# A change to a kernel

A Trainium2 kernel in raw Bass. Each change is traced through the code before it is run; then its result is given, and at the end why.

## The inputs

From the reference program:

~~~python
kernel_name = 'mk_macaron_d2_jaxref_r8_1c71b8'
~~~

The reference program's inputs, by name, type and shape:

~~~text
L0_attn_x: float32 [4, 512, 128]
L0_attn_wq: float32 [128, 128]
L0_attn_bq: float32 [128]
L0_attn_wk: float32 [128, 128]
L0_attn_bk: float32 [128]
L0_attn_wv: float32 [128, 128]
L0_attn_bv: float32 [128]
L0_attn_wo: float32 [128, 128]
L0_attn_bo: float32 [128]
L0_attn_rot_cos: float32 [512, 4]
L0_attn_rot_sin: float32 [512, 4]
L0_ffn_k0: bool [256, 512]
L0_ffn_k1: bool [512, 512]
L0_ffn_k2: bool [512, 128]
L0_ffn_s0: float32 []
L0_ffn_s1: float32 []
L0_ffn_s2: float32 []
L1_attn_W_write: float32 [128, 128]
L1_attn_W_read: float32 [128, 128]
L1_attn_W_beta: float32 [8, 128]
L1_attn_decay: float32 [8]
L1_ffn_Wqkv: float32 [6, 128, 3072]
L1_ffn_q_scale: float32 [6, 64]
L1_ffn_k_scale: float32 [6, 64]
L1_ffn_Wo: float32 [6, 1024, 128]
L1_ffn_ln_g: float32 [6, 128]
L1_ffn_ln_b: float32 [6, 128]
L1_ffn_W1: float32 [6, 128, 682]
L1_ffn_b1: float32 [6, 682]
L1_ffn_W2: float32 [6, 341, 128]
L1_ffn_b2: float32 [6, 128]
~~~

## The kernel

This version passes the check below. Parts that the changes do not touch are left out, as marked.

~~~python
from contextlib import ExitStack
import numpy as np
import concourse.bass as bass
from concourse import mybir
P = 128
F32 = mybir.dt.float32
BF16 = mybir.dt.bfloat16
U8 = mybir.dt.uint8
I32 = mybir.dt.int32
ALU = mybir.AluOpType
ACT = mybir.ActivationFunctionType
AXX = mybir.AxisListType.X
BATCH, SEQ, DIM = 4, 512, 128
TOKENS = BATCH * SEQ
TILES = SEQ // P
PER = BATCH * TILES
EPS = 1e-5
DEPTH, HEADS, DH, WIN = 6, 16, 64, 32
INNER = HEADS * DH
# ... lines 20 to 25 left out
FFB = -(-FF // P)
VEC = 3 + 2 * FFB
MASKED = -3.0e38
ROOT_BITS, NEWTONS = 0x5F3759DF, 3
# ... lines 30 to 36 left out
NORMS = 2 * HEADS + TILES
# ... lines 38 to 51 left out
class Step:
    def __init__(self, run, i, k):
        self.k, self.run, self.i = k, run, i
        self.T, self.A, self.B, self.C, self.D = [self.tile(age) for age in range(5)]
        self.chain, self.chain_before = self.chain_at(k), self.chain_at(k - 1)
        self.y, self.cen, self.bc, self.gate, self.up, self.down = [self.rows(at) for at in range(7, 13)]
# ... lines 58 to 77 left out
    def bias(self):
# ... lines 79 to 91 left out
def spread(ap, axis, shape):
    return ap.unsqueeze(axis).broadcast_to(shape)
class Semaphores:
    def __init__(self, nc, ctx, stage):
        self.nc, self.ctx, self.stage, self.held = nc, ctx, stage, {}
    def __call__(self, name):
        if name not in self.held:
            self.held[name] = self.ctx.enter_context(self.nc.semaphore(f"{self.stage}_{name}"))
        return self.held[name]
def windowed_layers(nc, run, sem, Z, consts, dram):
    tag = f"w{run}"
    ident, ident_b, mask = consts["ident"], consts["ident_b"], consts["mask"]
    centre, mean_col = consts["centre"], consts["mean_col"]
    N0, M0, L0 = run * TOTAL, run * DEPTH * BATCH, run * DEPTH
    ctx = ExitStack()
    with ctx:
        def sb(name, shape, dt=F32):
            return ctx.enter_context(nc.sbuf_tensor(f"{tag}_{name}", shape, dt))
        def ps(name, shape):
            return ctx.enter_context(nc.psum_tensor(f"{tag}_{name}", shape, F32))
        w_qk = sb("w_qk", [P, 2, 2 * INNER])
        w_vT = sb("w_vT", [P, PAIRS, DIM])
        w_o = sb("w_o", [P, PAIRS, DIM])
        w_vo = sb("w_vo", [P, 2, 2, PAIRS, DIM])
        w_1 = sb("w_1", [P, 2, 2 * FFB, P])
        w_2 = sb("w_2", [P, 2, FFB, DIM])
        vec = sb("vec", [P, 2, VEC])
        b_h = sb("b_h", [P, 2, 2 * FFB])
        qk_scale = sb("qk_scale", [P, 2, DEPTH, DH])
        rot = sb("rot", [P, 2, 2, TILES, DH])
        rot_l = sb("rot_l", [P, 2, 2, 2, TILES, DH])
        squares = sb("squares", [P, 2, INNER])
        turned = sb("turned", [P, 2, 2, INNER])
        sumsq = sb("sumsq", [P, NORMS])
# ... lines 126 to 132 stand in the diff
        qT = sb("qT", [P, PAIRS, P])
        kT = sb("kT", [P, PAIRS, HALO + SEQ])
        x_tok = sb("x_tok", [P, TILES, 2, DIM])
        probs = sb("probs", [P, HEADS, KEYS])
        neg_max = sb("neg_max", [P, HEADS])
        row_sum = sb("row_sum", [P, HEADS])
# ... lines 139 to 141 left out
        warm = sb("warm", [P, 1])
# ... lines 143 to 145 left out
        w_in = [sem("w_in_even"), sem("w_in_odd")]
        wvo_in, tab_in, edged, cleared = sem("wvo_in"), sem("tab_in"), sem("edged"), sem("cleared")
        w2_in = [sem("w2_in_even"), sem("w2_in_odd")]
        pe_q, pe_k, pe_tq, pe_tk, pe_s = sem("pe_q"), sem("pe_k"), sem("pe_tq"), sem("pe_tk"), sem("pe_s")
        pe_xt, pe_px, pe_y, pe_m = sem("pe_xt"), sem("pe_px"), sem("pe_y"), sem("pe_m")
        pe_cen, pe_var, pe_bc, pe_gate = sem("pe_cen"), sem("pe_var"), sem("pe_bc"), sem("pe_gate")
        pe_up, pe_down, pe_bias = sem("pe_up"), sem("pe_down"), sem("pe_bias")
# ... lines 153 to 160 stand in the diff
        pool_rot, pool_add, pool_newton, pool_inv, pool_qk, pool_p, pool_rstd = [
            sem(s) for s in ("pool_rot", "pool_add", "pool_newton", "pool_inv", "pool_qk", "pool_p", "pool_rstd")]
        ps_qk = ps("ps_qk", [P, 2, 512])
        ps_w = ps("ps_w", [P, 4, 512])
        ps_t, ps_s = ps_w[:, 0:2, :], ps_w[:, 2:4, :]
        ps_y = ps("ps_y", [P, 512])
# ... lines 167 to 169 left out
        block = ctx.enter_context(nc.Block())
        @block.sync
        def _(sp):
            def load_qk(l):
                sp.dma_start(w_qk[:, l % 2, :], dram["w_qk"][l]).then_inc(w_in[l % 2], 16)
            def load_vo(l):
                sp.dma_start(flat(w_vT[:]), dram["w_vT"][l]).then_inc(wvo_in, 16)
                sp.dma_start(flat(w_o[:]), dram["w_o"][l]).then_inc(wvo_in, 16)
            def load_feed_forward(l):
                sp.dma_start(flat(w_1[:, l % 2]), dram["w_1"][l]).then_inc(w2_in[l % 2], 16)
                sp.dma_start(flat(w_2[:, l % 2]), dram["w_2"][l]).then_inc(w2_in[l % 2], 16)
                sp.dma_start(vec[:, l % 2, :], dram["vec"][l]).then_inc(w2_in[l % 2], 16)
            load_qk(0)
            sp.dma_start(rot[:].rearrange("p a b t d -> p (a b t d)"), dram["rot"]).then_inc(tab_in, 16)
            sp.dma_start(qk_scale[:].rearrange("p a l d -> p (a l d)"), dram["qk_scale"]).then_inc(tab_in, 16)
            load_vo(0)
            load_feed_forward(0)
            load_qk(1)
            load_feed_forward(1)
            sp.wait_ge(pe_m, 4 * L0 + 4)
            load_vo(1)
            for l in range(2, DEPTH):
                sp.wait_ge(pe_m, 4 * (L0 + l))
                load_vo(l)
                sp.wait_ge(pe_k, N0 + PER * (l - 1))
                load_qk(l)
                sp.wait_ge(dve_z, M0 + BATCH * (l - 1))
                load_feed_forward(l)
        @block.tensor
        def _(pe):
            def project(T, which, done):
                for c in range(2):
                    cols = slice(which * INNER + c * 512, which * INNER + (c + 1) * 512)
                    last = nc.tensor.matmul(ps_qk[:, c, :], Z[:, T.col:T.col + P], w_qk[:, T.parity, cols],
                                            start=True, stop=True)
                last.then_inc(done, 1)
            def turn(B, which, done):
                for p in range(PAIRS):
                    last = nc.tensor.transpose(ps_t[:, p // 4, (p % 4) * P:(p % 4 + 1) * P],
                                               qk[:, B.odd, which, p * P:(p + 1) * P], ident[:])
# ... lines 210 to 280 left out
            def place_1(s):
# ... lines 282 to 293 left out
                if s.cen:
# ... lines 295 to 298 left out
                    pe.wait_ge(dve_y, s.cen.m + 1)
                    nc.tensor.matmul(ps_f[:], centre[:], Z[:, s.cen.col:s.cen.col + SEQ], start=True,
                                     stop=True).then_inc(pe_cen, 1)
# ... lines 302 to 307 left out
            def place_2(s):
# ... lines 309 to 313 left out
                if s.cen:
                    pe.wait_ge(act_cen, s.cen.m + 1)
# ... lines 316 to 318 left out
                    last.then_inc(pe_var, 1)
# ... lines 320 to 323 left out
            def place_3(s):
                if s.B and s.k % TILES == 0:
                    if s.cen:
                        pe.wait_ge(dve_var, s.cen.m + 1)
# ... lines 328 to 354 left out
            def step(s):
                T, A, B, C, D = s.T, s.A, s.B, s.C, s.D
                if T:
# ... lines 358 to 361 left out
                    if A:
                        pe.wait_ge(dve_turn, T.n * 2)
# ... lines 364 to 385 left out
                if T:
                    pe.wait_ge(dve_turn, T.n * 2 + 1)
# ... lines 388 to 407 left out
        def _(act):
            def square(T, which, done):
                act.wait_ge(done, T.n + 1)
                if T.k:
                    act.wait_ge(dve_ss, T.n * 2 + (which - 1))
                nc.scalar.activation(squares[:, which, :], flat(ps_qk[:]), ACT.Square).then_inc(act_sq, 1)
# ... lines 414 to 424 left out
            def gate(f, i):
# ... lines 426 to 428 left out
                nc.scalar.activation(hid[:, i, :], ps_f[:], ACT.Identity,
                                     bias=b_h[:, f.parity, FFB + i:FFB + i + 1]).then_inc(act_gate, 1)
            def step(s):
                T, B, C, D = s.T, s.B, s.C, s.D
# ... lines 433 to 457 left out
                if s.cen:
                    f = s.cen
                    act.wait_ge(pe_cen, f.m + 1)
                    nc.scalar.activation(xn_sq[:], ps_f[:], ACT.Square)
# ... lines 462 to 464 left out
                if T:
                    square(T, 1, pe_k)
# ... lines 467 to 477 left out
                if s.up:
                    nc.scalar.activation(warm[:], c_1_5[:, 0:1], ACT.Exp)
# ... lines 480 to 483 left out
            walk(act, run, step)
        @block.vector
        def _(dve):
            lower, upper = slice(0, 64), slice(64, P)
            nc.vector.memset(Z[:, 0:EDGE], 0.0)
            nc.vector.memset(Z[:, EDGE + BATCH * SPAN:], 0.0)
# ... lines 490 to 495 stand in the diff
                dve.wait_ge(act_sq, T.n * 2 + which + 1)
                if T.k:
                    dve.wait_ge(pool_add, T.n * 2 + (which - 1))
                cos = spread(rot_l[:, T.parity, which, 0, T.t, :], 1, [P, HEADS, DH])
                nc.vector.tensor_tensor(turned[:, which, 0, :].rearrange("p (h d) -> p h d", d=DH),
                                        flat(ps_qk[:]).rearrange("p (h d) -> p h d", d=DH), cos, ALU.mult)
# ... lines 502 to 504 left out
                nc.vector.tensor_tensor(turned[:, which, 1, :].rearrange("p (h two d) -> p h two d", two=2, d=HALF),
                                        swapped, sin, ALU.mult).then_inc(dve_turn, 1)
            def sum_squares(T, which):
                nc.vector.reduce_sum(sumsq[:, which * HEADS:(which + 1) * HEADS], squares[:, which, :]
                                     .rearrange("p (h d) -> p h d", d=DH), AXX).then_inc(dve_ss, 1)
# ... lines 510 to 513 left out
            def hidden(f, i):
# ... lines 515 to 517 left out
                nc.vector.scalar_tensor_tensor(hid[:, i, :], ps_f[:], b_h[:, f.parity, i:i + 1], hid[:, i, :],
                                               ALU.add, ALU.mult).then_inc(dve_hid, 1)
            def step(s):
                T, A, B, C, D = s.T, s.A, s.B, s.C, s.D
                if C:
# ... lines 523 to 527 left out
                    nc.vector.reciprocal(row_inv[:], row_sum[:]).then_inc(dve_inv, 1)
# ... lines 529 to 532 left out
                if s.down:
                    f = s.down
                    dve.wait_ge(pe_down, f.m + 1)
                    for half, at in ((lower, f.col), (upper, f.col + 1)):
                        rows = Z[half, at:at + SEQ]
                        last = nc.vector.scalar_tensor_tensor(rows, ps_f[half, :], vec[half, f.parity, VEC - 1:VEC], rows,
                                                              ALU.add, ALU.add)
                    last.then_inc(dve_z, 1)
                if C:
                    dve.wait_ge(pool_p, C.n + 1)
                    if D:
                        dve.wait_ge(pe_px, D.n + 1)
# ... lines 545 to 550 stand in the diff
                if s.bias():
                    layer, parity = s.bias()
                    dve.wait_ge(pe_bias, layer + 1)
                    nc.vector.tensor_tensor(b_h[:, parity, :], ps_f[:, 0:2 * FFB], vec[:, parity, 2:2 + 2 * FFB],
                                            ALU.add).then_inc(dve_bias, 1)
                if T:
                    rotate(T, 1)
                if s.up:
                    hidden(s.up, 1)
                if s.cen:
                    f = s.cen
                    dve.wait_ge(pe_var, f.m + 1)
                    nc.vector.tensor_scalar(sumsq[:, 2 * HEADS:NORMS], ps_f[:, 0:TILES], EPS, None,
                                            ALU.add).then_inc(dve_var, 1)
                if T:
                    sum_squares(T, 1)
                if s.chain is not None:
                    if T:
                        dve.wait_ge(dve_ss, T.n * 2 + 2)
                    if s.cen:
# ... lines 571 to 584 stand in the diff
                if B:
                    if C:
                        dve.wait_ge(dve_pt, C.n + 1)
                    dve.wait_ge(dve_max, B.n + 1)
                    by_half = lambda ap: ap.rearrange("p (h c) k -> p h c k", h=2)
                    nc.vector.tensor_tensor(probs[:].rearrange("p (c h) k -> p h c k", h=2), by_half(ps_heads),
                                            by_half(spread(neg_max[:], 2, [P, HEADS, KEYS])),
                                            ALU.add).then_inc(dve_sub, 1)
# ... lines 593 to 596 left out
                if s.y:
                    f = s.y
                    dve.wait_ge(pe_y, D.n + 1)
                    for half, at in ((lower, f.col), (upper, f.col + 1)):
                        rows = Z[half, at:at + SEQ]
                        last = nc.vector.tensor_tensor(rows, ps_y[half, :], rows, ALU.add)
# ... lines 603 to 605 left out
        @block.gpsimd
        def _(pool):
            def fold_scale(layer, parity):
                for which in range(2):
                    scale = qk_scale[:, which, bass.ds(layer, 1), :].rearrange("p a d -> p (a d)")
                    nc.gpsimd.tensor_tensor(rot_l[:, parity, which, 0, :, :], rot[:, which, 0, :, :],
                                            spread(scale, 1, [P, TILES, DH]), ALU.mult)
                    for d in range(2):
                        here = slice(d * HALF, (d + 1) * HALF)
                        there = slice((1 - d) * HALF, (2 - d) * HALF)
                        last = nc.gpsimd.tensor_tensor(rot_l[:, parity, which, 1, :, here], rot[:, which, 1, :, here],
                                                       spread(scale[:, there], 1, [P, TILES, HALF]), ALU.mult)
                last.then_inc(pool_rot, 1)
            def add(T, B, which, turned_out):
                pool.wait_ge(dve_turn, T.n * 2 + which + 1)
                if B:
                    pool.wait_ge(turned_out, B.n + 1)
                nc.gpsimd.tensor_tensor(qk[:, T.odd, which, :], turned[:, which, 0, :], turned[:, which, 1, :],
                                        ALU.add).then_inc(pool_add, 1)
            def invert_roots(chain, bc):
                pool.wait_ge(dve_guess, chain + 1)
                y = bits[:].bitcast(F32)
                for k in range(NEWTONS):
                    at = chain * (4 * NEWTONS - 1) + 4 * k
# ... lines 630 to 633 left out
                    nc.gpsimd.tensor_tensor(newton[:], newton[:], halved[:], ALU.mult).then_inc(pool_newton, 1)
                    pool.wait_ge(pool_newton, at + 2)
                    nc.gpsimd.tensor_tensor(newton[:], newton[:], c_1_5[:], ALU.add).then_inc(pool_newton, 1)
# ... lines 637 to 644 left out
                pool.wait_ge(pool_inv, chain + 1)
            def normalise(A, which):
                pool.wait_ge(pool_add, A.n * 2 + which + 1)
                heads = qk[:, A.odd, which, :].rearrange("p (h d) -> p h d", d=DH)
                inv = inv_norm[:, which * HEADS:(which + 1) * HEADS]
                nc.gpsimd.tensor_tensor(heads, heads, spread(inv, 2, [P, HEADS, DH]), ALU.mult).then_inc(pool_qk, 1)
            def step(s):
                T, A, B, C = s.T, s.A, s.B, s.C
                if s.chain_before is not None:
                    invert_roots(s.chain_before, s.bc)
                if C:
                    pool.wait_ge(dve_inv, C.n + 1)
# ... lines 657 to 669 left out
            nc.gpsimd.memset(c_1_5[:], 1.5)
# ... lines 671 to 673 left out
def rotary_tables():
# ... lines 675 to 678 left out
    base = ((half + 0.4 * DH) / (1.4 * DH)).astype(np.float64)
    scale = base[None, :] ** ((t[:, None] - SEQ // 2) / (WIN // 2)).astype(np.float64)
# ... lines 681 to 683 left out
    for s in (8.0 * scale, 1.0 / scale):
# ... lines 685 to 694 left out
def layer_weights(i, depth=DEPTH):
    A = lambda n: np.asarray(i[f"L1_ffn_{n}"])[:depth]
    w_qkv = A("Wqkv")
    out = {"w_qk": w_qkv[:, :, :2 * INNER],
           "w_vT": w_qkv[:, :, 2 * INNER:].transpose(0, 2, 1).reshape(depth, PAIRS, P, DIM).transpose(0, 2, 1, 3),
           "w_o": A("Wo").reshape(depth, PAIRS, P, DIM).transpose(0, 2, 1, 3)}
    w1 = np.zeros((depth, P, 2, FFB * P), np.float32)
    w1[:, :, 0, :FF], w1[:, :, 1, :FF] = A("W1")[:, :, :FF], A("W1")[:, :, FF:]
    w2 = np.zeros((depth, FFB * P, DIM), np.float32)
# ... lines 704 to 706 left out
    cols = [A("ln_g")[:, :, None], A("ln_b")[:, :, None], b1.reshape(depth, 2 * FFB, P).transpose(0, 2, 1),
            A("b2")[:, :, None]]
    out.update(w_1=w1, w_2=w2.reshape(depth, FFB, P, DIM).transpose(0, 2, 1, 3), vec=np.concatenate(cols, -1))
    scales = np.stack([A("q_scale"), A("k_scale")]).reshape(1, -1)
    out["qk_scale"] = np.broadcast_to(scales, (P, scales.shape[1]))
    return {k: np.ascontiguousarray(v.reshape(v.shape[:2] + (-1,)) if v.ndim > 2 else v) for k, v in out.items()}
H0, D0 = 16, 8
GROUPS = DIM // D0
TOK = SEQ // H0
QUADS = 4
J0 = H0 // QUADS
KB = SEQ // P
FF0 = 512
# ... lines 720 to 779 stand in the diff
    with ExitStack() as ctx:
        def sb(name, shape, dt=F32):
            return ctx.enter_context(nc.sbuf_tensor(f"{tag}_{name}", shape, dt))
        h0, h1 = sb("h0", [P, 2, BLK, SEQ]), sb("h1", [P, 2, BLK, SEQ])
        ps = ctx.enter_context(nc.psum_tensor(f"{tag}_ps", [P, 8, SEQ], F32))
        diff, ready, ready_1 = sem("diff"), sem("ready"), sem("ready_1")
        pe_0, pe_1, pe_2, act_0, act_1, dve_x = [sem(n) for n in ("pe_0", "pe_1", "pe_2", "act_0", "act_1", "dve_x")]
        block = ctx.enter_context(nc.Block())
        @block.tensor
        def _(pe):
            def first(c):
                n = run * BATCH + c
                for m in range(BLK):
                    if c:
                        pe.wait_ge(act_0, BLK * (n - 1) + m + 1)
                    nc.tensor.matmul(ps[:, m, :], w0[:, m * P:(m + 1) * P], xn[:, c * SEQ:(c + 1) * SEQ],
                                     start=True, stop=True).then_inc(pe_0, 1)
            pe.wait_ge(ready, 3)
            first(0)
            pe.wait_ge(ready_1, 2)
            for c in range(BATCH):
                n = run * BATCH + c
                pe.wait_ge(act_0, BLK * (n + 1))
                for m in range(BLK):
                    if BLK * c + m >= 2:
                        pe.wait_ge(act_1, BLK * n + m - 1)
                    for k in range(BLK):
                        last = nc.tensor.matmul(ps[:, 4 + m % 2, :], w1[:, k, m * P:(m + 1) * P], h0[:, c % 2, k, :],
                                                start=k == 0, stop=k == BLK - 1)
                    last.then_inc(pe_1, 1)
                if c + 1 < BATCH:
                    first(c + 1)
                pe.wait_ge(act_1, BLK * (n + 1))
                if c >= 2:
                    pe.wait_ge(dve_x, n - 1)
                for k in range(BLK):
                    last = nc.tensor.matmul(ps[:, 6 + c % 2, :], w2[:, k, :], h1[:, c % 2, k, :],
                                            start=k == 0, stop=k == BLK - 1)
                last.then_inc(pe_2, 1)
        @block.scalar
        def _(act):
            def first_out(c):
                n = run * BATCH + c
                for m in range(BLK):
                    act.wait_ge(pe_0, BLK * n + m + 1)
                    nc.scalar.activation(h0[:, c % 2, m, :], ps[:, m, :], ACT.Relu, scale=s_use[:, 0:1]).then_inc(act_0, 1)
            act.wait_ge(ready, 3)
            first_out(0)
            for c in range(BATCH):
                n = run * BATCH + c
                for m in range(BLK):
                    act.wait_ge(pe_1, BLK * n + m + 1)
                    nc.scalar.activation(h1[:, c % 2, m, :], ps[:, 4 + m % 2, :], ACT.Relu,
                                         scale=s_use[:, 1:2]).then_inc(act_1, 1)
                if c + 1 < BATCH:
                    first_out(c + 1)
        @block.vector
        def _(dve):
            if run == 0:
                k0, k1, k2, s_in = [signs[n] for n in ("k0", "k1", "k2", "s")]
                dve.wait_ge(signs["loaded"], 4 * 16)
                nc.vector.tensor_tensor(w0[:], k0[:, 0, :], k0[:, 1, :], ALU.subtract).then_inc(diff, 1)
                nc.vector.tensor_scalar(s_use[:, 0:2], s_in[:, 0:2], 2.0, None, ALU.mult).then_inc(ready, 1)
                nc.vector.tensor_scalar(s_use[:, 2:3], s_in[:, 2:3], 0.5, None, ALU.mult).then_inc(ready, 1)
                dve.wait_ge(diff, 1)
                nc.vector.tensor_scalar(w0[:], w0[:], 2.0, None, ALU.mult).then_inc(ready, 1)
                nc.vector.tensor_scalar(w1[:], k1[:], 2.0, -1.0, ALU.mult, ALU.add).then_inc(ready_1, 1)
                nc.vector.tensor_scalar(w2[:], k2[:], 2.0, -1.0, ALU.mult, ALU.add).then_inc(ready_1, 1)
            if prepare:
                prepare(dve)
            dve.wait_ge(ready, 3)
            for c in range(BATCH):
                n = run * BATCH + c
                cols = XT[:, c * SEQ:(c + 1) * SEQ]
                dve.wait_ge(pe_2, n + 1)
                nc.vector.scalar_tensor_tensor(cols, ps[:, 6 + c % 2, :], s_use[:, 2:3], cols,
                                               ALU.mult, ALU.add).then_inc(dve_x, 1)
            dve.wait_ge(dve_x, run * BATCH + BATCH)
def sign_tensors(sb):
    return dict(k0=sb("f_k0", [P, 2, FF0], U8), k1=sb("f_k1", [P, BLK, FF0], U8), k2=sb("f_k2", [P, BLK, DIM], U8),
                s=sb("f_s", [P, 3]), w0=sb("f_w0", [P, FF0]), w1=sb("f_w1", [P, BLK, FF0]), w2=sb("f_w2", [P, BLK, DIM]),
                s_use=sb("f_s_use", [P, 3]))
# ... lines 862 to 868 left out
    last = (J0 - 1) * QPAIRS
# ... lines 870 to 878 left out
    return dict(w_in=sb("m_w_in", [P, 2, DIM]), cs=sb("m_cs", [P, 2, D0 // 2]), b_in=sb("m_b_in", [P, 2, 2 * GROUPS]),
                turn=sb("m_turn", [P, 4]), w_v=sb("m_w_v", [P, DIM]), b_v=sb("m_b_v", [P, 1]), w_o=sb("m_w_o", [P, DIM]),
                b_o=sb("m_b_o", [P, 1]), w_r=sb("m_w_r", [P, 2, GROUPS, 32]), b_r=sb("m_b_r", [P, 2, GROUPS]),
                prod=sb("m_prod", [P, 4, 2 * GROUPS, D0 // 2]), shifted=sb("m_shifted", [P, 2 * GROUPS]))
def mixed_prepare(nc, sem, mixed):
    w_in, cs, w_r, b_r, prod, turn = [mixed[n] for n in ("w_in", "cs", "w_r", "b_r", "prod", "turn")]
    products, rotated, biased, ready = [sem(n) for n in ("products", "rotated", "biased", "prepared")]
    def on_vector(dve):
# ... lines 887 to 890 left out
        shape = [P, 2 * GROUPS, D0 // 2]
# ... lines 892 to 897 left out
        nc.vector.tensor_tensor(out[:, :, :, 0], prod[:, 0, :, :], prod[:, 1, :, :], ALU.subtract).then_inc(rotated, 1)
        nc.vector.tensor_tensor(out[:, :, :, 1], prod[:, 2, :, :], prod[:, 3, :, :], ALU.add).then_inc(rotated, 1)
        nc.vector.tensor_scalar(mixed["shifted"][:], mixed["b_in"][:, 1, :], turn[:, 1:2], None, ALU.mult).then_inc(rotated, 1)
        dve.wait_ge(rotated, 3)
        nc.vector.scalar_tensor_tensor(b_r[:].rearrange("p a g -> p (a g)"), mixed["b_in"][:, 0, :], turn[:, 0:1],
                                       mixed["shifted"][:], ALU.mult, ALU.add).then_inc(biased, 1)
        root = 1.0 / float(np.sqrt(D0))
        nc.vector.tensor_scalar(w_r[:, 0, :, :], w_r[:, 0, :, :], root, None, ALU.mult).then_inc(ready, 1)
        dve.wait_ge(biased, 1)
        nc.vector.tensor_scalar(b_r[:, 0, :], b_r[:, 0, :], root, None, ALU.mult).then_inc(ready, 1)
        nc.vector.tensor_scalar(b_r[:, 1, :], b_r[:, 1, :], turn[:, 3:4], None, ALU.add).then_inc(ready, 1)
        dve.wait_ge(ready, 3)
    return on_vector
def mixed_attention(nc, tag, XT, xn, consts, mixed):
    ident = consts["ident"]
    w_v, b_v, w_o, b_o, w_r, b_r = [mixed[n] for n in ("w_v", "b_v", "w_o", "b_o", "w_r", "b_r")]
    with ExitStack() as ctx:
        def sb(name, shape, dt=F32):
            return ctx.enter_context(nc.sbuf_tensor(f"{tag}_{name}", shape, dt))
        def sem(name):
            return ctx.enter_context(nc.semaphore(f"{tag}_{name}"))
# ... lines 919 to 926 left out
        inv = sb("inv", [P, KB, QUADS])
        o_tok = sb("o_tok", [P, KB, J0, QUADS, D0])
        o_rows = sb("o_rows", [P, SEQ])
        ps = ctx.enter_context(nc.psum_tensor(f"{tag}_ps", [P, 8, SEQ], F32))
        cleared = sem("cleared")
        pe_p, act_p, pe_v, dve_v, dve_vt = [sem(n) for n in ("pe_p", "act_p", "pe_v", "dve_v", "dve_vt")]
        pe_ring, dve_ring, pe_st, act_e = [sem(n) for n in ("pe_ring", "dve_ring", "pe_st", "act_e")]
        pe_o, act_o, dve_r = [sem(n) for n in ("pe_o", "act_o", "dve_r")]
        block = ctx.enter_context(nc.Block())
# ... lines 936 to 942 left out
        def _(pe):
# ... lines 944 to 969 left out
            for s in range(MIX_STEPS):
# ... lines 971 to 991 left out
                if 0 <= m < UNITS * KB:
# ... lines 993 to 998 left out
                    for r in range(QUADS):
                        k = 2 * m + (1 if r < 2 else 0)
                        last = nc.tensor.matmul(ps[32 * r:32 * r + D0 + 1, O_BANK, queries],
                                                V[:, u // J0, QUADS * (u % J0) + r, a, :], pT[:, k % 6, r % 2, queries],
                                                start=a == 0 and half == 0, stop=a == KB - 1,
                                                skip_group_check=True)
# ... lines 1005 to 1029 left out
        def _(act):
            for n in range(2 * GROUPS):
                act.wait_ge(pe_p, n + 1)
                which, g = n // GROUPS, n % GROUPS
                nc.scalar.activation((QT, KT)[which][:, :, g, :], ps[:, n % 4, :].rearrange("p (a t) -> p a t", t=TOK),
                                     ACT.Identity, bias=b_r[:, which, g:g + 1]).then_inc(act_p, 1)
            for k in range(PAIR_STEPS + 3):
                if k < PAIR_STEPS:
                    act.wait_ge(pe_st, k + 1)
                    if k >= 6:
                        act.wait_ge(pe_o, k // 2 - 2)
                    nc.scalar.activation(pT[:, k % 6].rearrange("p a q -> p (a q)"),
                                         ps[:, ST_BANK + 2 * (k % 2):ST_BANK + 2 * (k % 2) + 2, :].rearrange("p a q -> p (a q)"),
                                         ACT.Exp).then_inc(act_e, 1)
                u, at = divmod(k - QPAIRS - 2, QPAIRS)
                if at == 0 and 0 <= u < UNITS:
                    act.wait_ge(pe_o, KB * (u + 1))
                    if u >= 2:
                        act.wait_ge(pe_ring, ring_turn(u - 2) + 1)
                    nc.scalar.activation(oT[:, u % 2, :], ps[:, O_BANK, :], ACT.Copy).then_inc(act_o, 1)
        @block.vector
        def _(dve):
# ... lines 1052 to 1062 left out
            for s in range(MIX_STEPS):
# ... lines 1064 to 1097 left out
                if at == 0 and 0 <= u < UNITS and u % J0 == J0 - 1:
                    dve.wait_ge(pe_ring, n + 1)
                    cols = XT[:, u // J0 * SEQ:(u // J0 + 1) * SEQ].rearrange("p (t g) -> p g t", g=GROUPS)
# ... lines 1101 to 1105 left out
        def _(pool):
            nc.gpsimd.memset(neg_max[:], 0.0).then_inc(cleared, 1)
def mixed_weights(i):
    A = lambda n: np.asarray(i[f"L0_attn_{n}"])
# ... lines 1110 to 1124 left out
def sign_weights(i):
    A = lambda n: np.asarray(i[f"L0_ffn_{n}"])
# ... lines 1127 to 1173 left out
def delta_weights(i):
    A = lambda n: np.asarray(i[f"L1_attn_{n}"])
# ... lines 1176 to 1187 left out
def delta_memory(nc, tag, XT, xn, consts, weights):
    ident = consts["ident"]
    d_w, d_tab, fetched = weights
    with ExitStack() as ctx:
        def sb(name, shape, dt=F32):
            return ctx.enter_context(nc.sbuf_tensor(f"{tag}_{name}", shape, dt))
        def sem(name):
            return ctx.enter_context(nc.semaphore(f"{tag}_{name}"))
        tab, at = {}, 0
        for name, cols in TAB.items():
# ... lines 1198 to 1221 left out
        M_T = sb("M_T", [P, 2, HQ, 2, TILES, CH])
        sq = M_T[:].rearrange("p k h q t j -> p (k h q t j)")[:, 0:TOKENS]
# ... lines 1224 to 1227 left out
        X = sb("X", [P, TILES, HD, SUB])
        XTs = sb("XTs", [P, 2, SEQ])
        U = sb("U", [P, TILES, HD * DD + DD])
        S = sb("S", [P, 2, 2, HQ, SUB])
        kv = sb("kv", [P, 2, HQ * DD])
        oT = sb("oT", [P, 2, SEQ])
        ps = ctx.enter_context(nc.psum_tensor(f"{tag}_ps", [P, 8, 512], F32))
        mk = lambda names: [sem(n) for n in names.split()]
        cleared, pe_x, act_sq, dve_sum, act_root, dve_norm, dve_rk = mk("cleared pe_x act_sq dve_sum act_root dve_norm dve_rk")
# ... lines 1237 to 1242 left out
        block = ctx.enter_context(nc.Block())
# ... lines 1244 to 1249 left out
        def _(pe):
# ... lines 1251 to 1330 left out
            def coupling(b, t, q):
                for hr in range(HQ):
                    h = q * HQ + hr
                    for c in range(2):
                        src, dst = group(2 * c), group(2 * c + 1)
# ... lines 1336 to 1402 left out
            def state_step(b, n):
# ... lines 1404 to 1415 left out
                for q in range(2):
                    for hr in range(HQ):
                        g = group(hr)
                        last = nc.tensor.matmul(ps[g, 6, q * CH:(q + 1) * CH], S[g, n % 2, q, hr, :],
                                                wkbT[g, q, b, n * CH:(n + 1) * CH], start=True, stop=True,
                                                skip_group_check=True)
# ... lines 1422 to 1521 left out
        def _(act):
# ... lines 1523 to 1591 left out
        def _(dve):
# ... lines 1593 to 1625 left out
            nc.vector.tensor_scalar(total[:], e_total, tab["keep"][:, 0:1], tab["keep"][:, 1:2], ALU.mult,
                                    ALU.add).then_inc(dve_tab, 1)
# ... lines 1628 to 1664 left out
            def next_state(b, n):
# ... lines 1666 to 1677 left out
                nc.vector.tensor_tensor(oT[:, :, n * CH:(n + 1) * CH], oT[:, :, n * CH:(n + 1) * CH],
                                        ps[:, 7, 0:2 * CH].rearrange("p (q t) -> p q t", q=2), ALU.add).then_inc(dve_o, 1)
            def add_output(b):
                dve.wait_ge(pe_y, b + 1)
                dve.wait_ge(pool_xn, b + 1)
                cols = slice(b * SEQ, (b + 1) * SEQ)
                nc.vector.tensor_tensor(XT[:, cols], XT[:, cols], ps[:, 4, :], ALU.add).then_inc(dve_y, 1)
# ... lines 1685 to 1708 left out
            def levels(b):
# ... lines 1710 to 1715 left out
                for l in range(NL):
                    for k in range(4):
                        if k == 3:
                            dve.wait_ge(pe_ring, ring_use(b, f"W{l}") + 1)
                            nc.vector.tensor_tensor(V[:].rearrange("p r g q t j -> p (r g q t) j"),
                                                    pair(b, f"W{l}").rearrange("p (m j) -> p m j", j=SUB),
                                                    spread(tab["ident32"], 1, [P, 2 * 2 * 2 * TILES, SUB]),
                                                    ALU.add).then_inc(dve_v, 1)
# ... lines 1724 to 1743 left out
            for b in range(BATCH):
# ... lines 1745 to 1754 left out
                for c in range(2):
                    g = group(2 * c + 1)
                    nc.vector.tensor_tensor(Y[g].rearrange("p t h j -> p (t h j)"), pair(b, "Y2")[g],
                                            R[g, b * TILES:(b + 1) * TILES].rearrange("p t h j -> p (t h j)"),
                                            ALU.add).then_inc(dve_y2, 1)
# ... lines 1760 to 1770 left out
        def _(pool):
# ... lines 1772 to 1791 left out
            def unit_diagonal(b):
                pool.wait_ge(dve_t0, 2 * b + 2)
                M = T[:].rearrange("p h q t j -> p (h q t) j")
                nc.gpsimd.tensor_tensor(M, M, spread(tab["ident32"], 1, [P, HQ * 2 * TILES, SUB]), ALU.add).then_inc(pool_t, 1)
# ... lines 1796 to 1804 left out
            for b in range(BATCH):
# ... lines 1806 to 1814 left out
                if b == 0:
                    scale_writes(3)
                    for k in range(BATCH):
                        cols = slice(k * SEQ, (k + 1) * SEQ)
                        nc.gpsimd.tensor_tensor(XT[:, cols], XT[:, cols], xn[:, cols], ALU.add).then_inc(pool_xn, 1)
                decay_reads(b)
def half_sum(nc, run, added, XT, ZT, fetch=()):
    with nc.Block() as block:
        @block.sync
        def _(sp):
            for dst, src, fetched in fetch:
                sp.dma_start(dst[:], src).then_inc(fetched, 16)
        @block.vector
        def _(dve):
            for half, at in ((slice(0, 64), EDGE), (slice(64, P), EDGE + 1)):
                x = XT[half, :].rearrange("p (b t) -> p b t", b=BATCH)
                z = ZT[half, at:at + BATCH * SPAN].rearrange("p (b t) -> p b t", b=BATCH)[:, :, 0:SEQ]
                nc.vector.scalar_tensor_tensor(x, z, 0.5, x, ALU.mult, ALU.add).then_inc(added, 1)
            dve.wait_ge(added, 2 * run + 2)
def build(nc, dram, out):
    with ExitStack() as ctx:
# ... lines 1836 to 1842 stand in the diff
        loaded, ready, stored, added, fetched = [
            ctx.enter_context(nc.semaphore(n)) for n in ("loaded", "ready", "stored", "added", "fetched")]
        norm_sems, sign_sems, window_sems, mixed_sems = [
            Semaphores(nc, ctx, s) for s in ("norm", "sign", "window", "mixed")]
        front = ExitStack()
        front_sb = lambda name, shape, dt=F32: front.enter_context(nc.sbuf_tensor(name, shape, dt))
        signs, mixed = sign_tensors(front_sb), mixed_tensors(front_sb)
        signs["loaded"], mixed["loaded"] = sign_sems("loaded"), mixed_sems("loaded")
        with nc.Block() as block:
            @block.sync
            def _(sp):
                sp.dma_start(XT[:], dram["x"]).then_inc(loaded, 16)
                sp.dma_start(ident[:], dram["ident"]).then_inc(loaded, 16)
                sp.dma_start(mask_in[:].rearrange("p a k -> p (a k)"), dram["mask"]).then_inc(loaded, 16)
                for name in ("k0", "k1", "k2"):
                    sp.dma_start(signs[name][:].rearrange("p a b -> p (a b)"), dram[name]).then_inc(signs["loaded"], 16)
                sp.dma_start(signs["s"][:], dram["s"]).then_inc(signs["loaded"], 16)
                for name in ("w_in", "cs", "b_in"):
                    sp.dma_start(mixed[name][:].rearrange("p a b -> p (a b)"), dram[name]).then_inc(mixed["loaded"], 16)
                for name, given in (("turn", "turn"), ("w_v", "w_v"), ("b_v", "b_v"), ("w_o", "a_w_o"), ("b_o", "b_o")):
# ... lines 1863 to 1869 stand in the diff
                dve.wait_ge(loaded, 3 * 16)
                nc.vector.tensor_copy(ident_b[:], ident[:]).then_inc(ready, 1)
# ... lines 1872 to 1879 stand in the diff
        layer_norm(nc, 1, norm_sems, XT, ZT, consts)
        mixed_attention(nc, "a0", XT, ZT, consts, mixed)
        layer_norm(nc, 2, norm_sems, XT, ZT, consts)
        sign_ffn(nc, 1, sign_sems, XT, ZT, signs)
        front.close()
        layer_norm(nc, 3, norm_sems, XT, ZT, consts, shifted=True)
        windowed_layers(nc, 0, window_sems, ZT, consts, dram)
        d_w, d_tab = [sb(n, [P, dram[n].shape[1]]) for n in ("d_w", "d_tab")]
        half_sum(nc, 0, added, XT, ZT, ((d_w, dram["d_w"], fetched), (d_tab, dram["d_tab"], fetched)))
        layer_norm(nc, 4, norm_sems, XT, ZT, consts)
        delta_memory(nc, "a1", XT, ZT, consts, (d_w, d_tab, fetched))
        layer_norm(nc, 5, norm_sems, XT, ZT, consts, shifted=True)
        windowed_layers(nc, 1, window_sems, ZT, consts, dram)
        half_sum(nc, 1, added, XT, ZT)
        with nc.Block() as block:
            @block.sync
            def _(sp):
                sp.dma_start(out, XT[:]).then_inc(stored, 16)
                sp.wait_ge(stored, 16)
def kernel(**inputs):
    import concourse.bacc as bacc
    from concourse.bass_utils import run_bass_kernel_spmd as run
    arrays = {"x": np.ascontiguousarray(np.asarray(inputs["L0_attn_x"]).reshape(TOKENS, DIM).T),
              "ident": np.eye(P, dtype=np.float32), "mask": window_mask(), "rot": rotary_tables()}
# ... lines 1904 to 1906 left out
    dram = {name: nc.dram_tensor(f"in_{name}", a.shape, mybir.dt.from_np(a.dtype), kind="ExternalInput").ap()
            for name, a in arrays.items()}
    out = nc.dram_tensor("out", (DIM, TOKENS), F32, kind="ExternalOutput").ap()
    build(nc, dram, out)
    result = run(nc, [{f"in_{name}": a for name, a in arrays.items()}], core_ids=[0]).results[0]["out"]
    return np.ascontiguousarray(result.T).reshape(BATCH, SEQ, DIM)
~~~

## The check

Each version is built for the chip and then run in the instruction-level simulator with its race detector on. The run must end, and the outputs must be finite and agree with the reference within bounds. A version can fail by a data race, a semaphore race, a deadlock, NaN or inf, wrong values, a read of memory that it has not written, or a refusal by the build. The simulator fills memory that was never written with NaN and refuses most reads of bytes that still belong to an earlier tile.

## Change 1, to the kernel above

~~~diff
--- before.py
+++ after.py
@@ -126,7 +126,7 @@
         bits = sb("bits", [P, NORMS], I32)
         newton = sb("newton", [P, NORMS])
         halved = sb("halved", [P, NORMS])
-        c_1_5 = sb("c_1_5", [P, NORMS])
+        c_1_5, c_zero, c_seed = sb("c_1_5", [P, NORMS]), sb("c_zero", [P, NORMS]), sb("c_seed", [P, NORMS])
         inv_norm = sb("inv_norm", [P, NORMS])
         rstd = sb("rstd", [P, TILES])
         qk = sb("qk", [P, 2, 2, INNER])
@@ -153,8 +153,7 @@
         act_sq, act_tq, act_tk, act_xt = sem("act_sq"), sem("act_tq"), sem("act_tk"), sem("act_xt")
         act_px, act_exp, act_m = sem("act_px"), sem("act_exp"), sem("act_m")
         act_cen, act_gate, act_gelu = sem("act_cen"), sem("act_gate"), sem("act_gelu")
-        dve_turn, dve_ss, dve_floor, dve_shift, dve_guess = [
-            sem(s) for s in ("dve_turn", "dve_ss", "dve_floor", "dve_shift", "dve_guess")]
+        dve_turn, dve_ss, dve_floor, dve_guess = [sem(s) for s in ("dve_turn", "dve_ss", "dve_floor", "dve_guess")]
         dve_max, dve_sub, dve_sum, dve_inv, dve_pt = sem("dve_max"), sem("dve_sub"), sem("dve_sum"), sem("dve_inv"), sem("dve_pt")
         dve_y, dve_var, dve_xn, dve_hid, dve_z, dve_bias = [
             sem(s) for s in ("dve_y", "dve_var", "dve_xn", "dve_hid", "dve_z", "dve_bias")]
@@ -490,6 +489,8 @@
             ends = Z[:, EDGE:EDGE + BATCH * SPAN].rearrange("p (b t) -> p b t", b=BATCH)
             nc.vector.memset(ends[lower, :, SEQ:SPAN], 0.0)
             nc.vector.memset(ends[upper, :, 0:1], 0.0)
+            nc.vector.memset(c_zero[:], 0.0)
+            nc.vector.memset(c_seed[:], float(ROOT_BITS))
             nc.vector.memset(sumsq[:], 1.0).then_inc(edged, 1)
             dve.wait_ge(edged, run + 1)
             def rotate(T, which):
@@ -545,6 +546,8 @@
                     nc.vector.transpose(pT[:].rearrange("p a h q -> p h a q"),
                                         probs[:].rearrange("p h (a k) -> p h a k", a=2)).then_inc(dve_pt, 1)
                 if T:
+                    if s.chain_before is not None:
+                        dve.wait_ge(dve_guess, s.chain_before + 1)
                     sum_squares(T, 0)
                 if s.up:
                     hidden(s.up, 0)
@@ -571,14 +574,11 @@
                         dve.wait_ge(dve_var, s.cen.m + 1)
                     if s.k:
                         dve.wait_ge(pool_inv, s.chain)
-                    nc.vector.tensor_scalar(halved[:], sumsq[:], 1e-24, -0.5, ALU.max, ALU.mult)
-                    nc.vector.tensor_scalar_max(sumsq[:], sumsq[:], 1e-24).then_inc(dve_floor, 1)
+                    nc.vector.scalar_tensor_tensor(sumsq[:], sumsq[:], 1e-24, sumsq[:], ALU.max, ALU.max).then_inc(dve_floor, 1)
                     dve.wait_ge(dve_floor, s.chain + 1)
-                    nc.vector.tensor_scalar(bits[:], sumsq[:].bitcast(I32), 1, None,
-                                            ALU.logical_shift_right).then_inc(dve_shift, 1)
-                    dve.wait_ge(dve_shift, s.chain + 1)
-                    nc.vector.tensor_scalar(bits[:], bits[:], -1.0, float(ROOT_BITS),
-                                            ALU.mult, ALU.add).then_inc(dve_guess, 1)
+                    nc.vector.scalar_tensor_tensor(bits[:], sumsq[:].bitcast(I32), -0.5, c_seed[:], ALU.mult, ALU.add)
+                    nc.vector.scalar_tensor_tensor(halved[:], sumsq[:], -0.5, c_zero[:], ALU.mult,
+                                                   ALU.add).then_inc(dve_guess, 1)
                 if B:
                     dve.wait_ge(pe_s, B.n + 1)
                     nc.vector.tensor_reduce(neg_max[:], ps_heads, AXX, ALU.max, negate=True).then_inc(dve_max, 1)
@@ -720,60 +720,87 @@
 BLK = FF0 // P
 def layer_norm(nc, run, sem, src, dst, consts, shifted=False):
     tag, base = f"n{run}", run * BATCH
-    mean_w, eps = consts["mean_w"], consts["eps"]
-    quad = P // BATCH
+    ident, centre, mean_col, eps = consts["ident"], consts["centre"], consts["mean_col"], consts["eps"]
     with ExitStack() as ctx:
-        std = ctx.enter_context(nc.sbuf_tensor(f"{tag}_std", [P, SEQ], F32))
-        sel = ctx.enter_context(nc.sbuf_tensor(f"{tag}_sel", [P, BATCH, P], F32))
-        sq = ctx.enter_context(nc.sbuf_tensor(f"{tag}_sq", [P, BATCH, SEQ], F32))
-        ps = ctx.enter_context(nc.psum_tensor(f"{tag}_ps", [P, 5, SEQ], F32))
-        cen = ctx.enter_context(nc.sbuf_tensor(f"{tag}_cen", [P, TOKENS], F32)) if shifted else dst
-        mean_s, cen_s, sq_s, var_s, std_s, inv_s, sel_s, rep_s, out_s = [
-            sem(n) for n in ("mean", "cen", "sq", "var", "std", "inv", "sel", "rep", "out")]
+        def sb(name, shape):
+            return ctx.enter_context(nc.sbuf_tensor(f"{tag}_{name}", shape, F32))
+        std, inv, warm, sq = sb("std", [P, BATCH, TILES]), sb("inv", [P, BATCH, TILES]), sb("warm", [P, 1]), sb("sq", [P, BATCH, SEQ])
+        ps = ctx.enter_context(nc.psum_tensor(f"{tag}_ps", [P, BATCH, SEQ], F32))
+        ps_v = ctx.enter_context(nc.psum_tensor(f"{tag}_ps_v", [P, BATCH, SEQ], F32))
+        cen = sb("cen", [P, TOKENS]) if shifted else dst
+        pe_cen, act_sq, dve_cen, pe_var, act_std, dve_inv, pe_rep, dve_out = [
+            sem(n) for n in ("pe_cen", "act_sq", "dve_cen", "pe_var", "act_std", "dve_inv", "pe_rep", "dve_out")]
         block = ctx.enter_context(nc.Block())
         cols = [slice(b * SEQ, (b + 1) * SEQ) for b in range(BATCH)]
         @block.tensor
         def _(pe):
-            for b in range(BATCH):
-                nc.tensor.matmul(ps[:, b, :], mean_w[:], src[:, cols[b]], start=True, stop=True).then_inc(mean_s, 1)
-            for b in range(BATCH):
-                pe.wait_ge(sq_s, base + b + 1)
-                last = nc.tensor.matmul(ps[b * quad:(b + 1) * quad, BATCH, :], mean_w[:, 0:quad], sq[:, b, :],
-                                        start=True, stop=True)
-            last.then_inc(var_s, 1)
-            pe.wait_ge(sel_s, BATCH * (run + 1) + run + 1)
-            pe.wait_ge(inv_s, run + 1)
-            for b in range(BATCH):
-                nc.tensor.matmul(ps[:, b, :], sel[:, b, :], std[:], start=True, stop=True).then_inc(rep_s, 1)
+            def centred(b):
+                nc.tensor.matmul(ps[:, b, :], centre[:], src[:, cols[b]], start=True, stop=True).then_inc(pe_cen, 1)
+            def variance(b):
+                pe.wait_ge(act_sq, base + b + 1)
+                for t in range(TILES):
+                    last = nc.tensor.matmul(ps_v[:, b, t:t + 1], sq[:, b, t * P:(t + 1) * P], mean_col[:],
+                                            start=True, stop=True, skip_group_check=True)
+                last.then_inc(pe_var, 1)
+            def columns(b):
+                pe.wait_ge(dve_cen, base + b + 1)
+                pe.wait_ge(dve_inv, base + b + 1)
+                for t in range(TILES):
+                    last = nc.tensor.transpose(ps[:, b, t * P:(t + 1) * P], inv[:, b, t:t + 1].broadcast_to([P, P]), ident[:])
+                last.then_inc(pe_rep, 1)
+            for b in range(3):
+                centred(b)
+            variance(0)
+            centred(3)
+            for b in range(1, BATCH):
+                variance(b)
+                columns(b - 1)
+            columns(BATCH - 1)
         @block.scalar
         def _(act):
+            def square(b):
+                act.wait_ge(pe_cen, base + b + 1)
+                nc.scalar.activation(sq[:, b, :], ps[:, b, :], ACT.Square).then_inc(act_sq, 1)
+            def root(b):
+                act.wait_ge(pe_var, base + b + 1)
+                nc.scalar.activation(std[:, b, :], ps_v[:, b, 0:TILES], ACT.Sqrt, bias=eps[:, 0:1]).then_inc(act_std, 1)
+            nc.scalar.activation(warm[:], eps[:, 0:1], ACT.Sqrt)
+            square(0)
+            square(1)
             for b in range(BATCH):
-                act.wait_ge(cen_s, base + b + 1)
-                nc.scalar.activation(sq[:, b, :], cen[:, cols[b]], ACT.Square).then_inc(sq_s, 1)
-            act.wait_ge(var_s, run + 1)
-            nc.scalar.activation(std[:], ps[:, BATCH, :], ACT.Sqrt, bias=eps[:, 0:1]).then_inc(std_s, 1)
-        @block.gpsimd
-        def _(pool):
-            nc.gpsimd.memset(sel[:], 0.0).then_inc(sel_s, 1)
-            for b in range(BATCH):
-                pool.wait_ge(sel_s, (BATCH + 1) * run + b + 1)
-                nc.gpsimd.memset(sel[b * quad:b * quad + 1, b, :], 1.0).then_inc(sel_s, 1)
+                root(b)
+                if b + 2 < BATCH:
+                    square(b + 2)
         @block.vector
         def _(dve):
-            for b in range(BATCH):
-                dve.wait_ge(mean_s, base + b + 1)
-                nc.vector.tensor_tensor(cen[:, cols[b]], src[:, cols[b]], ps[:, b, :], ALU.subtract).then_inc(cen_s, 1)
-            dve.wait_ge(std_s, run + 1)
-            nc.vector.reciprocal(std[:], std[:]).then_inc(inv_s, 1)
-            for b in range(BATCH):
-                dve.wait_ge(rep_s, base + b + 1)
+            def keep(b):
+                dve.wait_ge(act_sq, base + b + 1)
+                nc.vector.tensor_copy(cen[:, cols[b]], ps[:, b, :]).then_inc(dve_cen, 1)
+            def invert(b):
+                dve.wait_ge(act_std, base + b + 1)
+                nc.vector.reciprocal(inv[:, b, :], std[:, b, :]).then_inc(dve_inv, 1)
+            def scale(b):
+                dve.wait_ge(pe_rep, base + b + 1)
+                dve.wait_ge(dve_cen, base + b + 1)
                 if shifted:
                     for half, at in ((slice(0, 64), EDGE + SPAN * b), (slice(64, P), EDGE + SPAN * b + 1)):
                         last = nc.vector.tensor_tensor(dst[half, at:at + SEQ], cen[half, cols[b]], ps[half, b, :], ALU.mult)
-                    last.then_inc(out_s, 1)
+                    last.then_inc(dve_out, 1)
                 else:
-                    nc.vector.tensor_tensor(dst[:, cols[b]], dst[:, cols[b]], ps[:, b, :], ALU.mult).then_inc(out_s, 1)
-            dve.wait_ge(out_s, base + BATCH)
+                    nc.vector.tensor_tensor(dst[:, cols[b]], dst[:, cols[b]], ps[:, b, :], ALU.mult).then_inc(dve_out, 1)
+            keep(0)
+            keep(1)
+            invert(0)
+            keep(2)
+            invert(1)
+            scale(0)
+            keep(3)
+            invert(2)
+            scale(1)
+            invert(3)
+            scale(2)
+            scale(3)
+            dve.wait_ge(dve_out, base + BATCH)
 def sign_ffn(nc, run, sem, XT, xn, signs, prepare=None):
     tag = f"f{run}"
     w0, w1, w2, s_use = [signs[n] for n in ("w0", "w1", "w2", "s_use")]
@@ -1836,7 +1863,7 @@
         def sb(name, shape, dt=F32):
             return ctx.enter_context(nc.sbuf_tensor(name, shape, dt))
         XT, ZT = sb("XT", [P, TOKENS]), sb("ZT", [P, TOKENS + 2 * P])
-        ident, ident_b, mean_w = sb("ident", [P, P]), sb("ident_b", [P, P], BF16), sb("mean_w", [P, P])
+        ident, ident_b = sb("ident", [P, P]), sb("ident_b", [P, P], BF16)
         centre, mean_col = sb("centre", [P, P]), sb("mean_col", [P, 1])
         mask_in, mask = sb("mask_in", [P, 2, KEYS]), sb("mask", [P, 2, KEYS], BF16)
         eps, one = sb("eps", [P, 1]), sb("one", [P, 1])
@@ -1863,7 +1890,6 @@
                     sp.dma_start(mixed[name][:], dram[given]).then_inc(mixed["loaded"], 16)
             @block.vector
             def _(dve):
-                nc.vector.memset(mean_w[:], 1.0 / DIM).then_inc(ready, 1)
                 nc.vector.memset(eps[:], EPS).then_inc(ready, 1)
                 nc.vector.memset(one[:], 1.0).then_inc(ready, 1)
                 nc.vector.memset(ZT[:, TOKENS:], 0.0).then_inc(ready, 1)
@@ -1872,8 +1898,8 @@
                 nc.vector.tensor_copy(mask[:], mask_in[:]).then_inc(ready, 1)
                 nc.vector.tensor_scalar(centre[:], ident[:], 1.0 / DIM, None, ALU.subtract).then_inc(ready, 1)
                 nc.vector.memset(mean_col[:], 1.0 / DIM).then_inc(ready, 1)
-                dve.wait_ge(ready, 8)
-        consts = dict(ident=ident, ident_b=ident_b, mean_w=mean_w, mask=mask, eps=eps, one=one, centre=centre,
+                dve.wait_ge(ready, 7)
+        consts = dict(ident=ident, ident_b=ident_b, mask=mask, eps=eps, one=one, centre=centre,
                       mean_col=mean_col)
         layer_norm(nc, 0, norm_sems, XT, ZT, consts)
         sign_ffn(nc, 0, sign_sems, XT, ZT, signs, mixed_prepare(nc, mixed_sems, mixed))
~~~

### Trace

1. Hunks in order.
- H1: adds `c_zero`, `c_seed`, [P, NORMS] fp32; NORMS = 2·16+4 = 36.
- H2: drops semaphore `dve_shift`.
- H3: memsets of `c_zero`, `c_seed` on VectorE before the `sumsq` memset that increments `edged`.
- H4: `dve_guess` wait before `sum_squares(T, 0)`.
- H5: seed chain rewritten: `sumsq` floored in place (`dve_floor`), `bits` in one op, `halved` last (`dve_guess`).
- H6: `layer_norm` rewritten: `std`, `inv` [P,4,4], `warm`, `sq`; PSUM `ps`, `ps_v`; eight new semaphores; `sel` and the GpSimd block go.
- H7–H9: `mean_w` and its memset go; `ready` wait 8→7.

2. `ready` count. Remaining increments: `eps`, `one`, `ZT` tail, `ident_b`, `mask`, `centre`, `mean_col` = 7; with `mean_w` that was 8. All come from VectorE, so 7 means `centre` and `mean_col` are written before `layer_norm` 0.

3. First reads of `c_zero`, `c_seed`. Both memsets precede `memset(sumsq[:], 1.0).then_inc(edged, 1)`, and `dve.wait_ge(edged, run + 1)` follows. The Trainium skill, PSUM — Partial Sum Buffer, states the VectorE queue is strict FIFO and that engine-attached increments fire at completion. The memsets sit ahead of the incrementing one in that queue, as the `Z` memsets do, and the reader is the same engine, many waits later. Space: 288 bytes more per partition.

4. Seed values. Old: ROOT − (i >> 1), the subtraction computed in fp32. New: i·(−0.5) + c_seed, with i converted from int32 to fp32. i is near 1e9, so rounding is about 64–128 units out of a 2^23 mantissa, a relative seed change near 1e-5; three Newton steps absorb it. Largest i for a finite positive value is 0x7F7FFFFF, half of which is below ROOT, so the result is positive and fits int32. `max(max(s,1e-24), s)` equals the floor. `halved` = −0.5·floored s + 0, as before. Whether the builder accepts an I32 input and output beside an F32 second tensor in `scalar_tensor_tensor`: the Trainium skill does not say; all SBUF inputs start at partition 0.

5. Chain ordering. `dve_floor` ≥ chain+1 orders both reads of `sumsq` after the floor. GpSimd's `pool.wait_ge(dve_guess, chain + 1)` now follows the `halved` op, which is queued after the `bits` op, so both are covered. Rewrites of `bits`/`halved` are behind `dve.wait_ge(pool_inv, s.chain)` as before.

6. Write-after-read on `sumsq`. Before, the last read (the shift) was followed by a self-wait on `dve_shift`. Now the last read is the `halved` op. Next writers: `sum_squares(T, 0)` has the new wait `dve_guess ≥ chain_before+1`, already incremented by the previous step, so no hang. `sum_squares(T, 1)` comes after that wait. The `s.cen` write to `sumsq[:, 32:36]` is covered when T exists. In a step without T, the wait is skipped: does something else order it? That write follows `dve.wait_ge(pe_var, f.m + 1)`; whether that path passes through the previous `dve_guess` lies in `chain_at`, `rows` and lines 523–527, which are left out. From the printed lines: the floor op is behind `pool_inv ≥ s.chain`, which follows `dve_guess`, and steps with C self-wait on later VectorE increments such as `dve_pt` and `dve_max` when B exists. No printed line shows an uncovered case.

7. PSUM space in `layer_norm`. `ps` [P,4,512] fp32 is 4 banks, `ps_v` 4 banks: 8 of 8, one bank per b in each. Both leave with the ExitStack. SBUF shrinks: `std` 2 KiB and `sel` 2 KiB go, 132 bytes come.

8. Bank `ps[:, b]`, access by access. PE `centred(b)` writes (pe_cen b+1). ACT `square(b)` waits on it and reads. DVE `keep(b)` waits `act_sq ≥ base+b+1`, so it reads only after ACT has finished; no two readers together. `columns(b)` overwrites after `dve_cen ≥ base+b+1`, which implies act_sq. `scale(b)` reads after `pe_rep ≥ base+b+1`. Every pair is chained.

9. Bank `ps_v[:, b]`. Four matmuls, lhsT `sq[:, b, t*P:(t+1)*P]` [128,128], rhs `mean_col` [128,1], output column t. Each has start=True; per the Trainium skill, PSUM — Partial Sum Buffer, that clears written-bits over the bank, not data, so columns 0..3 keep their values and nothing accumulates. `root(b)` reads `0:TILES` after `pe_var ≥ base+b+1`, incremented by the last matmul; only written columns are read. `variance(b+1)` uses another bank. Whether a one-column fp32 moving operand builds is not settled by a printed line; lines 316–318 that fill `ps_f[:, 0:TILES]` are left out.

10. Counts. Each of the eight semaphores gets one increment per b, in ascending b on a single engine: pe_cen 0,1,2,3; pe_var 0..3; pe_rep 0..3; act_sq 0,1,2,3; act_std 0..3; dve_cen, dve_inv, dve_out 0..3. So run r ends at 4r+4 and base = 4·run holds for runs 0–5; run 5 waits 21..24.

11. Deadlock, run 0. PE: c0 c1 c2 v0 c3 v1 col0 v2 col1 v3 col2 col3. ACT: sq0 sq1 root0 sq2 root1 sq3 root2 root3. DVE: k0 k1 i0 k2 i1 s0 k3 i2 s1 i3 s2 s3.
sq0, sq1 follow c0, c1; v0 follows sq0; root0; sq2; c3; v1; root1; sq3. col0 needs k0, i0 (root0): met. DVE k2 (sq2), i1 (root1), s0 (col0), k3 (sq3). v2 (sq2), root2, i2. col1 needs k1, i1: met. s1. v3 (sq3), root3, i3. col2 needs i2; col3 needs k3, i3; s2, s3. All queues drain.

12. Values. `centre` = I − 1/128 is symmetric, so `ps[:, b]` = x − mean over features. `ps_v[p, b, t]` = mean of squares for token t·128+p. `std` = sqrt(var+eps), `inv` its reciprocal, written after `act_std`. Transposing `inv[:, b, t]` broadcast to [P,P] gives out[i, j] = inv[j], so column t·128+j carries token t·128+j on every partition, matching `cen[:, cols[b]]`. The shifted halves are unchanged. The zero-step input to the transpose is read from SBUF with dim 0 the partition; the Trainium skill does not say that such a step is refused.

13. Remaining SBUF accesses. `keep(b)` writes `dst` (ZT) or `cen`; `scale(b)` self-waits on `dve_cen`. `src` is XT, only read. `warm` is written once from `eps`, and nothing reads it. `sq[:, b]` is read by PE after `act_sq`. The final `dve_out` wait implies every PE and ACT increment; the `warm` op precedes `square(0)` in ACT's queue. The removed GpSimd block carried only `sel` waits.

14. Weighing. No printed line gives a certain fault. The riskiest new access is the `halved` op's read of `sumsq` against the next step's writes, closed by `dve.wait_ge(dve_guess, s.chain_before + 1)` for steps with T; steps without T rest on omitted lines. Next come builder acceptance of the broadcast transpose and the mixed-dtype op. The forecast is a pass.

Verdict before the run: it passes the check (chance of passing: 72 in 100).

### Result

The version passed the check. It also gave the right result on a Trainium2 chip.

## Why change 1 passed

A near version failed with a data race:

~~~text
RaceCondition: Single-core race (core 0)
WRITE(w0_sumsq) without proper synchronization with prior op READ(w0_sumsq) which is DVE instruction #424, but this WRITE is only synchronized with DVE instructions through #422.
Prior Instruction I-15133 : DVE TensorScalarPtr out=[dt.float32@w0_halved_set:[[36, 128], [1, 36]]] in=[dt.float32@w0_sumsq_set:[[36, 128], [1, 36]], -0.5, dt.float32@w0_c_zero_set:[[36, 128], [1, 36]]] op0=AluOpType.mult reverse0=False op1=AluOpType.add reverse1=False apply_transpose=False is_tensor_scalar_addr=False is_scalar_tensor_tensor=True is_tensor_tensor_scan=False negate_second_output=False  update:S[window_dve_guess]++1
[cut]
~~~

From that version to this one:

~~~diff
--- before.py
+++ after.py
@@ -547,4 +547,6 @@
                                         probs[:].rearrange("p h (a k) -> p h a k", a=2)).then_inc(dve_pt, 1)
                 if T:
+                    if s.chain_before is not None:
+                        dve.wait_ge(dve_guess, s.chain_before + 1)
                     sum_squares(T, 0)
                 if s.up:
~~~

The weakest point was the last read of `sumsq` in the seed chain. In the earlier kernel that read was the shift, followed by `dve.wait_ge(dve_shift, s.chain + 1)`, so VectorE passed a wait on it before any later write. The change drops `dve_shift` and makes the `halved` op, which increments `dve_guess`, the last reader. The next step's `sum_squares(T, 0)` rewrites `sumsq[:, 0:16]` on the same engine.

The rule comes from the message: on VectorE a write must be ordered, by a wait or an explicit drain, after another instruction's earlier read of the same bytes, even on one engine. Without the wait, the near version's WRITE(w0_sumsq) was synchronized only through DVE #422, while the read is #424, I-15133, the `halved` op with `update:S[window_dve_guess]++1`. #422 is likely the floor op covered by `dve_floor`, two ops earlier. The message is cut before the writer, which is likely `sum_squares(T, 0)`.

`dve.wait_ge(dve_guess, s.chain_before + 1)` waits for that very increment, and it also precedes `sum_squares(T, 1)` and the `s.cen` write in steps with T. The Trainium skill, VectorE: DVE Perf Modes, measures a same-engine read-after-write hazard. It does not cover write-after-read, and no chip result is shown for the near version.

The trace in hindsight. The forecast was right. Step 6 decided it, and step 14 named the read that the near version's message reports and the wait that its diff adds. Step 6 rested on left-out lines (`chain_at`, `rows`) for steps without T; the race detector reported nothing there. Steps 4, 9 and 12 left builder acceptance open: the I32 `scalar_tensor_tensor` beside an fp32 `c_seed`, the one-column `mean_col` matmul and the `broadcast_to([P, P])` transpose. The build and the correct chip result settle all three for this kernel.

To carry over. When a rewrite removes a same-engine wait or moves the last read of a reused buffer, find that buffer's next write in the following loop step and check that a wait that covers the new last reader, or an explicit drain, precedes it.
